# A change to a kernel

A Trainium2 kernel in Tile for eight cores. Each change is traced through the code before it is run; then its result is given, and at the end why.

## The inputs

From the reference program:

~~~python
kernel_name = 'mk_xattn_ffn_d1_seqx_r4_3e3110'
~~~

The reference program's inputs, by name, type and shape, before any split over the cores:

~~~text
x: bfloat16 [1, 2048, 256]
ctx_1024: bfloat16 [1, 1601, 256]
L0_xattn_Wq: bfloat16 [256, 256]
L0_xattn_bq: bfloat16 [256]
L0_xattn_Wk: bfloat16 [256, 256]
L0_xattn_bk: bfloat16 [256]
L0_xattn_Wv: bfloat16 [256, 256]
L0_xattn_bv: bfloat16 [256]
L0_xattn_Wo: bfloat16 [256, 256]
L0_xattn_bo: bfloat16 [256]
L0_ffn_W_in: bfloat16 [256, 1024]
L0_ffn_b_in: bfloat16 [1024]
L0_ffn_W_out: bfloat16 [1024, 256]
L0_ffn_b_out: bfloat16 [256]
~~~

## The kernel

This version passes the check below.

~~~python
import numpy as np
import ml_dtypes
from concourse import bass, bass_isa, library_config, mybir
from concourse.libnrt import PhysicalAddress
from concourse.replica_groups import get_dma_mask_from_physical, logical_to_physical_core_id
F32 = mybir.dt.float32
F32R = mybir.dt.float32r
BF = mybir.dt.bfloat16
ALU = mybir.AluOpType
ACT = mybir.ActivationFunctionType
AX = mybir.AxisListType
I16 = mybir.dt.int16
L=2048
def slot_freqs(s):
    if s:
        return [(s+128*k,kind,2.0) for k in range(16) for kind in (0,1)]
    o=[(128*k,0,1.0 if k in(0,8) else 2.0) for k in range(9)]+[(128*k,1,2.0) for k in range(1,8)]
    return o+[(64+128*k,kind,2.0) for k in range(8) for kind in (0,1)]
def make_tables():
    t1=np.arange(128); t2=np.arange(16)
    F1=np.zeros((128,128)); F1inv=np.zeros((128,128))
    for s in range(64):
        if s==0:
            F1[:,0]=1; F1[:,1]=(-1.0)**t1
            F1inv[0]=1; F1inv[1]=(-1.0)**t1
        else:
            F1[:,2*s]=np.cos(2*np.pi*s*t1/128); F1[:,2*s+1]=-np.sin(2*np.pi*s*t1/128)
            F1inv[2*s]=np.cos(2*np.pi*s*t1/128); F1inv[2*s+1]=-np.sin(2*np.pi*s*t1/128)
    G=np.zeros((8,128,2,2,128))
    TA=np.zeros((8,128,2,2,16))
    CT=np.zeros((8,128,2,2,128))
    AB=np.zeros((8,128,2,2,2,16))
    G1=np.zeros((8,128,2,2,8,8)); G2=np.zeros((8,128,2,2,8,8))
    tau1=np.arange(16); tau2=np.arange(128)
    for r in range(8):
        for g in range(2):
            for sl in range(4):
                s=8*r+4*g+sl
                for i,(f,kind,c) in enumerate(slot_freqs(s)):
                    p=32*sl+i
                    w=2*np.pi*f/L
                    for R in range(8):
                        for tp in range(2):
                            th=w*(2*R+tp)
                            k0=16*R+8*g+2*sl
                            if s==0:
                                comp=0 if f%128==0 else 1
                                G[r,k0+comp,g,tp,p]=np.cos(th) if kind==0 else -np.sin(th)
                            elif kind==0:
                                G[r,k0,g,tp,p]=np.cos(th); G[r,k0+1,g,tp,p]=np.sin(th)
                            else:
                                G[r,k0,g,tp,p]=-np.sin(th); G[r,k0+1,g,tp,p]=np.cos(th)
                    CT[r,p,g,0]=np.cos(w*tau2); CT[r,p,g,1]=np.sin(w*tau2)
                    C=np.cos(128*w*tau1); S=np.sin(128*w*tau1)
                    cc=c/L/256
                    if kind==0:
                        TA[r,p,g,0]=cc*C; TA[r,p,g,1]=-cc*S
                    else:
                        sg=1.0 if f<1024 else -1.0
                        TA[r,p,g,0]=sg*cc*S; TA[r,p,g,1]=sg*cc*C
                    AB[r,p,g,0,0]=C; AB[r,p,g,0,1]=-S
                    AB[r,p,g,1,0]=S; AB[r,p,g,1,1]=C
                    for R in range(8):
                        for lp in range(2):
                            th=w*(2*R+lp); ct,st=np.cos(th)*c/L,np.sin(th)*c/L
                            re1,re2=(ct,-st) if kind==0 else (-st,-ct)
                            im1,im2=(st,ct) if kind==0 else (ct,-st)
                            if s==0:
                                comp=0 if f%128==0 else 1
                                G1[r,p,g,lp,R,2*sl+comp]=re1; G2[r,p,g,lp,R,2*sl+comp]=re2
                            else:
                                G1[r,p,g,lp,R,2*sl]=re1; G2[r,p,g,lp,R,2*sl]=re2
                                G1[r,p,g,lp,R,2*sl+1]=im1; G2[r,p,g,lp,R,2*sl+1]=im2
    return F1,F1inv,G,TA,CT,AB,G1,G2
def r11(a):
    u = np.ascontiguousarray(np.asarray(a, np.float32)).view(np.uint32)
    u = (u + np.uint32(0x7FF) + ((u >> np.uint32(12)) & np.uint32(1))) & np.uint32(0xFFFFF000)
    return u.view(np.float32)
def input_shard_spec():
    return {
        "L0_ffn_W_in": (None, ("core_a", "core_b", "hbm")),
        "L0_ffn_W_out": (("core_a", "core_b", "hbm"), None),
    }
def kernel(tc, ins, outs):
    nc = tc.nc
    F1, F1inv, G, TA, CT, ABT, G1, G2 = make_tables()
    bf = lambda a: np.ascontiguousarray(a, dtype=np.float32).astype(ml_dtypes.bfloat16)
    c_f1 = nc.inline_tensor(r11(F1), name="c_f1")
    sel = np.tile(np.eye(16, dtype=np.float32), (8, 1))
    c_id = nc.inline_tensor(np.concatenate([np.eye(128, dtype=np.float32), sel], 1), name="c_id")
    F1invp = F1inv.reshape(8, 2, 8, 128).transpose(1, 0, 2, 3).reshape(128, 128)
    c_f1inv = nc.inline_tensor(bf(F1invp), name="c_f1inv")
    rows = np.zeros((8, 3, 128), np.float32)
    rows[0, 0] = F1[100]
    rows[:, 1:] = F1[:100].sum(0)
    rows[0, 1] += F1[100]
    c_f1r = nc.inline_tensor(r11(rows[:, 0]), name="c_f1r")
    hi = bf(rows.reshape(8, 384))
    lo = bf(rows.reshape(8, 384) - hi.astype(np.float32))
    c_row = nc.inline_tensor(np.stack([hi, lo], 1), name="c_row")
    Gv = G.reshape(8, 8, 2, 8, 2, 2, 128)
    Gn = np.stack([Gv[:, :, g, :, g] for g in range(2)], 0)
    Gn = Gn.transpose(1, 4, 2, 3, 0, 5).reshape(8, 128, 256)
    c_g = nc.inline_tensor(r11(Gn), name="c_g")
    c_pf = nc.inline_tensor(
        np.concatenate(
            [r11(CT.reshape(8, 128, 512)), TA.reshape(8, 128, 64), ABT.reshape(8, 128, 128)], 2
        ).astype(np.float32),
        name="c_pf",
    )
    WC = CT.transpose(0, 4, 2, 3, 1).reshape(8, 128, 512)
    c_pb = nc.inline_tensor(
        bf(np.concatenate([WC, G1.reshape(8, 128, 256), G2.reshape(8, 128, 256)], 2)), name="c_pb"
    )
    x, ctx, out = ins["x"], ins["ctx_1024"], outs[0]
    w = lambda n: ins["L0_xattn_" + n]
    ff = lambda n: ins["L0_ffn_" + n]
    pid = nc.sync.partition_id()
    with (
        tc.sbuf_pool(name="sb", bufs=1) as sb,
        tc.psum_pool(name="psw", bufs=1) as psw,
    ):
        T = lambda shape, dt, name: sb.tile(shape, dt, name=name)
        xt = T([128, 2, 256], BF, "xt")
        ct = T([128, 2, 256], BF, "ct")
        f1 = T([128, 128], F32R, "f1")
        g_r = T([128, 2, 128], F32R, "g_r")
        pf = T([128, 704], F32R, "pf")
        pb = T([128, 1024], BF, "pb")
        cid = T([128, 144], F32, "cid")
        f1inv = T([128, 128], BF, "f1inv")
        wq = T([128, 2, 256], BF, "wq")
        wk = T([128, 2, 256], BF, "wk")
        wv = T([128, 2, 256], BF, "wv")
        wo = T([128, 2, 256], BF, "wo")
        wi = T([128, 2, 128], BF, "wi")
        wu = T([128, 256], BF, "wu")
        f1k = T([101, 128], F32R, "f1k")
        prow = T([128, 3, 128], BF, "prow")
        brow = T([128, 3, 256], BF, "brow")
        binr = T([8, 128], BF, "binr")
        bo_b = T([128, 256], BF, "bo_b")
        bout_b = T([128, 256], BF, "bout_b")
        dk = T([128, 2, 256], F32R, "dk")
        dq = T([128, 2, 256], F32R, "dq")
        dv = T([128, 2, 258], BF, "dv")
        dw = T([128, 8, 512], BF, "dw")
        dc = T([128, 128], F32, "dc")
        da = T([128, 2, 258], BF, "da")
        dm1 = T([128, 8], F32, "dm1")
        dm2 = T([128, 8], F32, "dm2")
        do = T([128, 8, 2, 256], BF, "do")
        ident, sel16 = cid[:, 0:128], cid[:, 128:144]
        ct_r = pf[:, 0:512].rearrange("p (g x t) -> p g x t", g=2, x=2)
        ta = pf[:, 512:576].bitcast(F32).rearrange("p (g f) -> p g f", g=2)
        abt = pf[:, 576:704].bitcast(F32).rearrange("p (g a f) -> p g a f", g=2, a=2)
        wc = pb[:, 0:512].rearrange("t (g x p) -> t g x p", g=2, x=2)
        g1 = pb[:, 512:768].rearrange("p (g f) -> p g f", g=2)
        g2 = pb[:, 768:1024].rearrange("p (g f) -> p g f", g=2)
        eps = T([128, 1], F32, "eps")
        scr = T([128, 8], F32, "scr")
        orow = T([128, 128], BF, "orow")
        ones_f = T([128, 128], F32, "ones_f")
        q15 = T([128, 8], F32, "q15")
        heat = T([128, 512], BF, "heat")
        nc.vector.memset(eps[:], 1e-5)
        nc.vector.memset(heat[:], 0.0)
        nc.vector.memset(brow[:], 0.0)
        nc.vector.memset(prow[:], 0.0)
        nc.vector.memset(orow[:], 0.0)
        nc.vector.memset(orow[0:1, 0:1], 128.0)
        with tc.manual_schedule(), tc.collective(
            replica_groups=[list(range(8))],
            shared_outs=[dk[:], dq[:], dv[:], dw[:], dc[:], da[:], dm1[:], dm2[:], do[:]],
            sems=16,
        ) as cc:
            sems = iter(list(cc.sems))
            def send(dst, src, **kw):
                sem = next(sems)
                inc = cc.remote_dma_broadcast_einops(dst, src, remote_sem=sem, **kw)
                cc.wait_inc(sem, inc, acquire=[dst])
            E1 = dict(rearrange="R (S g p) c -> S (R p) g c", sizes={"g": 2, "p": 8})
            V, A, PE, PO = nc.vector, nc.scalar, nc.tensor, nc.gpsimd
            mm = PE.matmul
            def warm(n):
                for _ in range(n):
                    mm(p_heat[:], lhsT=heat[:, 0:128], rhs=heat[:], start=True, stop=True)
            dyn = lambda t: t[bass.ds(pid, 1), :, :].rearrange("o p f -> (o p) f")
            wld = lambda n: w(n).rearrange("(k p) c -> p k c", p=128)
            xv = x.rearrange("o (p s) c -> p (o s c)", s=16)
            cv = ctx[0, 0:1600, :].rearrange("(p s) c -> p (s c)", s=16)
            nc.sync.dma_start(out=xt[:].rearrange("p a c -> p (a c)"), in_=xv[:, bass.ds(pid * 512, 512)])
            nc.sync.dma_start(out=ct[0:100, :, :].rearrange("p a c -> p (a c)"), in_=cv[:, bass.ds(pid * 512, 512)])
            nc.sync.dma_start(out=f1k[100:101, :].bitcast(F32), in_=c_f1r[bass.ds(pid, 1), :])
            nc.sync.dma_start(
                out=prow[0:2, :, :].rearrange("o a f -> o (a f)"),
                in_=c_row[bass.ds(pid, 1), :, :].rearrange("o p f -> (o p) f"),
            )
            nc.sync.dma_start(out=pf[:, 0:576].bitcast(F32), in_=dyn(c_pf)[:, 0:576])
            nc.sync.dma_start(out=g_r[:].rearrange("p g f -> p (g f)").bitcast(F32), in_=dyn(c_g))
            nc.sync.dma_start(out=wv[:], in_=wld("Wv"))
            nc.sync.dma_start(out=wo[:], in_=wld("Wo"))
            nc.sync.dma_start(out=wu[:], in_=ff("W_out")[:, :])
            nc.scalar.dma_start(out=f1[:].bitcast(F32), in_=c_f1[:, :])
            nc.scalar.dma_start(out=f1k[0:100, :].bitcast(F32), in_=c_f1[0:100, :])
            nc.scalar.dma_start(out=cid[:], in_=c_id[:, :])
            nc.scalar.dma_start(out=wk[:], in_=wld("Wk"))
            nc.scalar.dma_start(out=wq[:], in_=wld("Wq"))
            PO.dma_start(out=ct[100:101, 0, :], in_=ctx[0, 1600:1601, :])
            for i, n in ((1, "bk"), (0, "bq")):
                PO.dma_start(out=brow[0:2, i, :], in_=w(n)[:].partition_broadcast(2))
            PO.dma_start(out=brow[0:2, 2, :], in_=w("bv")[:].partition_broadcast(2))
            V.memset(ones_f[:], 1.0)
            V.memset(q15[:], 1.0 / 32767.0)
            A.activation(scr[:, 0:1], eps[:], ACT.Sqrt)
            p_heat = psw.tile([128, 512], F32, name="p_heat")
            warm(10)
            st = T([128, 2, 6], F32, "st")
            mv = T([128, 2, 2], F32, "mv")
            sd = T([128, 2], F32, "sd")
            rs = T([128, 2], F32, "rs")
            h = [T([128, 256], F32R, f"h{t}") for t in range(2)]
            ctr = [T([101 - t, 256], F32R, f"ctr{t}") for t in range(2)]
            wkr = T([128, 2, 256], F32R, "wkr")
            wqr = T([128, 2, 256], F32R, "wqr")
            cfr = [T([128, 2, 128], F32R, f"cfr{t}") for t in range(2)]
            uk = [T([128, 256], F32R, f"uk{t}") for t in range(2)]
            hfr = [T([128, 2, 128], F32R, f"hfr{t}") for t in range(2)]
            uq = [T([128, 256], F32R, f"uq{t}") for t in range(2)]
            cfb = T([128, 2, 2, 128], BF, "cfb")
            gb = T([128, 2, 128], BF, "gb")
            idb = T([128, 128], BF, "idb")
            idr = T([128, 128], F32R, "idr")
            woc = T([128, 2, 258], BF, "woc")
            def root(tp):
                A.activation(sd[:, tp : tp + 1], mv[:, tp, 1:2], ACT.Sqrt, bias=eps[:], scale=1.0)
            def norm(tp):
                V.tensor_scalar(
                    out=h[tp][:], in0=xt[:, tp, :], scalar1=mv[:, tp, 0:1], scalar2=rs[:, tp : tp + 1],
                    op0=ALU.subtract, op1=ALU.mult,
                )
            PO.tensor_copy(wkr[:], wk[:])
            PO.tensor_copy(wqr[:], wq[:])
            PO.tensor_copy(idb[:], ident)
            PO.memset(woc[:, :, 256:258], 0.0)
            V.bn_stats(st[:, 0, :], xt[:, 0, :])
            V.bn_aggr(mv[:, 0, :], st[:, 0, :])
            root(0)
            A.copy(ctr[0][:], ct[0:101, 0, :])
            V.bn_stats(st[:, 1, :], xt[:, 1, :])
            V.reciprocal(rs[:, 0:1], sd[:, 0:1])
            V.bn_aggr(mv[:, 1, :], st[:, 1, :])
            root(1)
            A.copy(ctr[1][:], ct[0:100, 1, :])
            norm(0)
            V.reciprocal(rs[:, 1:2], sd[:, 1:2])
            norm(1)
            with tc.psum_pool(name="ps1", bufs=1) as ps1:
                PP = lambda shape, name: ps1.tile(shape, F32, name=name)
                p_uk = [PP([128, 256], f"p_uk{t}") for t in range(2)]
                p_uq = [PP([128, 256], f"p_uq{t}") for t in range(2)]
                p_cf = [PP([128, 2, 128], f"p_cf{t}") for t in range(2)]
                p_hf0 = PP([128, 2, 128], "p_hf0")
                p_hf = [p_hf0, p_cf[0]]
                def dft_x(tp):
                    for dh in range(2):
                        mm(
                            p_hf[tp][:, dh, :], lhsT=h[tp][:, dh * 128 : dh * 128 + 128], rhs=f1[:],
                            start=True, stop=True,
                        )
                    V.tensor_copy(hfr[tp][:], p_hf[tp][:])
                def dft_c(tp):
                    for dh in range(2):
                        mm(
                            p_cf[tp][:, dh, :], lhsT=ctr[tp][:, dh * 128 : dh * 128 + 128],
                            rhs=(f1k[:], f1[0:100, :])[tp], start=True, stop=True,
                        )
                    A.copy(cfr[tp][:], p_cf[tp][:])
                def project(p, tp, src, wr, dst, cp):
                    for dh in range(2):
                        mm(p[tp][:], lhsT=src[tp][:, dh, :], rhs=wr[:, dh, :], start=False, stop=dh == 1)
                    cp(dst[tp][:], p[tp][:])
                def sendkq(d, u, tp):
                    send(d[64 * tp : 64 * tp + 64], u[tp][:], **E1)
                def bias_q(tp):
                    mm(p_uq[tp][:], lhsT=orow[:], rhs=brow[:, 0, :], start=True, stop=False)
                def bias_k(tp):
                    mm(p_uk[tp][:], lhsT=prow[:, 1 + tp, :], rhs=brow[:, 1, :], start=True, stop=False)
                dft_c(0)
                dft_x(0)
                dft_c(1)
                bias_k(0)
                bias_k(1)
                project(p_uk, 0, cfr, wkr, uk, A.copy)
                sendkq(dk, uk, 0)
                dft_x(1)
                project(p_uk, 1, cfr, wkr, uk, A.copy)
                sendkq(dk, uk, 1)
                bias_q(0)
                bias_q(1)
                project(p_uq, 0, hfr, wqr, uq, V.tensor_copy)
                sendkq(dq, uq, 0)
                project(p_uq, 1, hfr, wqr, uq, A.copy)
                sendkq(dq, uq, 1)
                warm(1)
                for tp in range(2):
                    V.tensor_copy(cfb[:, :, tp, :], cfr[tp][:].bitcast(F32))
                PO.memset(wi[:, 0, 0:2], 0.0)
                nm = T([128, 2], F32, "nm")
                PO.memset(pf[:, 576:578].bitcast(F32), 0.0)
                PO.memset(pb[:, 0:2], 0.0)
                PO.tensor_copy(gb[:], g_r[:].bitcast(F32))
                PO.tensor_copy(idr[:], ident)
                PO.tensor_scalar(out=nm[:], in0=mv[:, :, 0], scalar1=-1.0, scalar2=None, op0=ALU.mult)
                nc.sync.dma_start(out=wi[:], in_=ff("W_in").rearrange("(k p) c -> p k c", p=128))
                nc.sync.dma_start(out=pf[:, 576:704].bitcast(F32), in_=dyn(c_pf)[:, 576:704])
                nc.sync.dma_start(out=pb[:], in_=dyn(c_pb))
                nc.sync.dma_start(out=bo_b[:], in_=w("bo")[:].partition_broadcast(128))
                nc.sync.dma_start(out=bout_b[:], in_=ff("b_out")[:].partition_broadcast(128))
                nc.sync.dma_start(out=f1inv[:], in_=c_f1inv[:, :])
                nc.sync.dma_start(out=binr[:], in_=ff("b_in").rearrange("(j p) -> j p", p=128))
            with tc.psum_pool(name="ps", bufs=1) as ps:
                def P(shape, name, dt=F32, tag="A", bufs=5):
                    return ps.tile(shape, dt, name=name, tag=tag, bufs=bufs)
                wos = T([128, 2], F32, "wos")
                wom = T([128, 2], F32, "wom")
                vfb = T([128, 2, 256], BF, "vfb")
                wsrc = T([128, 256], BF, "wsrc")
                bcol = T([128, 8], F32, "bcol")
                wmine = T([128, 512], BF, "wmine")
                am = T([128, 2], F32, "am")
                sc = T([128, 2], F32, "sc")
                isc = T([128, 2], F32, "isc")
                wtmp = T([128, 2, 256], I16, "wtmp")
                wib = T([128, 256], BF, "wib")
                def scale_w(i, src):
                    V.tensor_reduce(out=am[:, i : i + 1], in_=src, axis=AX.X, op=ALU.max, apply_absolute_value=True)
                    V.tensor_scalar(
                        out=isc[:, i : i + 1], in0=am[:, i : i + 1], scalar1=1e-8, scalar2=1.0 / 127.0,
                        op0=ALU.max, op1=ALU.mult,
                    )
                    V.reciprocal(sc[:, i : i + 1], isc[:, i : i + 1])
                def quant_w(eng, i, src, dst):
                    eng.tensor_scalar(
                        out=wtmp[:, i, :], in0=src, scalar1=sc[:, i : i + 1], scalar2=None, op0=ALU.mult
                    )
                    eng.tensor_scalar(
                        out=dst, in0=wtmp[:, i, :], scalar1=isc[:, i : i + 1], scalar2=None, op0=ALU.mult
                    )
                scale_w(1, wu[:])
                V.reduce_sum(wos[:], wo[:], axis=AX.X)
                quant_w(PO, 1, wu[:], wmine[:, 256:512])
                zk = T([128, 2, 256], F32, "zk")
                pq = T([128, 2], F32, "pq")
                junk = T([128, 2, 256], F32, "junk")
                taq = T([128, 2, 32], F32R, "taq")
                p_vf = [P([128, 256], f"p_vf{ch}") for ch in range(2)]
                def values(ch):
                    for dh in range(2):
                        mm(
                            p_vf[ch][:], lhsT=wv[:, dh, ch * 128 : ch * 128 + 128],
                            rhs=cfb[:, dh].rearrange("p t f -> p (t f)"), start=dh == 0, stop=False,
                        )
                    mm(
                        p_vf[ch][:], lhsT=brow[:, 2, ch * 128 : ch * 128 + 128],
                        rhs=prow[:, 1:3, :].rearrange("p t f -> p (t f)"), start=False, stop=True,
                    )
                values(0)
                for g in range(2):
                    p = P([128, 256], f"p_zk{g}")
                    mm(p[:], lhsT=g_r[:, g, :], rhs=dk[:, g, :], start=True, stop=True)
                    A.copy(zk[:, g, :], p[:])
                values(1)
                A.copy(vfb[:, 0, :], p_vf[0][:])
                A.copy(vfb[:, 1, :], p_vf[1][:])
                p_zq = []
                for g in range(2):
                    p = P([128, 256], f"p_zq{g}")
                    mm(p[:], lhsT=g_r[:, g, :], rhs=dq[:, g, :], start=True, stop=True)
                    p_zq.append(p)
                warm(3)
                p_c = P([16, 128], "p_c", tag="S", bufs=2)
                for g in range(2):
                    V.tensor_tensor_reduce(
                        out=junk[:, g, :], in0=p_zq[g][:], in1=zk[:, g, :], scale=1.0, scalar=0.0,
                        op0=ALU.mult, op1=ALU.add, accum_out=pq[:, g : g + 1],
                    )
                    if g == 0:
                        A.activation(taq[:, g, :], ta[:, g, :], ACT.Copy, scale=pq[:, g : g + 1])
                    else:
                        V.tensor_scalar(
                            out=taq[:, g, :], in0=ta[:, g, :], scalar1=pq[:, g : g + 1], scalar2=None, op0=ALU.mult
                        )
                    for xx in range(2):
                        mm(
                            p_c[:], lhsT=taq[:, g, xx * 16 : xx * 16 + 16], rhs=ct_r[:, g, xx, :],
                            start=g == 0 and xx == 0, stop=g == 1 and xx == 1,
                        )
                p_wt = P([128, 256], "p_wt", dt=BF, tag="S", bufs=2)
                for k in range(2):
                    PE.transpose(p_wt[:, k * 128 : k * 128 + 128], wi[:, k, :], idb[:])
                V.tensor_scalar(out=wom[:], in0=wos[:], scalar1=1.0 / 256, scalar2=None, op0=ALU.mult)
                V.tensor_scalar(out=woc[:, :, 256], in0=wos[:], scalar1=1.0 / 256, scalar2=None, op0=ALU.mult)
                V.tensor_scalar(
                    out=woc[:, 0, 0:256], in0=wo[:, 0, :], scalar1=wom[:, 0:1], scalar2=None, op0=ALU.subtract
                )
                cpart = T([16, 128], F32, "cpart")
                A.copy(cpart[:], p_c[:])
                A.copy(wsrc[:], p_wt[:])
                send(dc[:], cpart[:], repeat="R p c -> S (R p) c")
                V.tensor_scalar(
                    out=woc[:, 1, 0:256], in0=wo[:, 1, :], scalar1=wom[:, 1:2], scalar2=None, op0=ALU.subtract
                )
                uv = [T([128, 258], BF, f"uv{t}") for t in range(2)]
                for tp in range(2):
                    p_uv = P([128, 258], f"p_uv{tp}")
                    for ch in range(2):
                        mm(
                            p_uv[:], lhsT=vfb[:, ch, tp * 128 : tp * 128 + 128], rhs=woc[:, ch, :],
                            start=ch == 0, stop=ch == 1,
                        )
                    A.copy(uv[tp][:], p_uv[:])
                    send(dv[64 * tp : 64 * tp + 64], uv[tp][:], **E1)
                bom = T([128, 2], F32, "bom")
                boc = T([128, 256], F32, "boc")
                xc = T([128, 2, 258], F32R, "xc")
                A.activation(junk[:, 0, :], bo_b[:], ACT.Copy, scale=1.0 / 256, accum_out=bom[:, 0:1])
                A.mul(bom[:, 1:2], bom[:, 0:1], -1.0)
                scale_w(0, wsrc[:])
                V.tensor_scalar(out=wtmp[:, 0, :], in0=wsrc[:], scalar1=sc[:, 0:1], scalar2=None, op0=ALU.mult)
                A.activation(wib[:], wtmp[:, 0, :], ACT.Copy, scale=isc[:, 0:1])
                A.activation(boc[:], bo_b[:], ACT.Identity, bias=bom[:, 1:2], scale=1.0)
                warm(2)
                p_s = P([16, 128], "p_s", tag="S", bufs=2)
                mm(p_s[:], lhsT=sel16, rhs=dc[:], start=True, stop=True)
                m16 = T([16, 16], F32, "m16")
                wrk = T([16, 128], F32, "wrk")
                corr = T([16, 128], F32, "corr")
                mblk = T([16, 2, 16, 8], F32, "mblk")
                diag = cid[0:16, 0:16].unsqueeze(2).to_broadcast([16, 16, 8])
                warm(2)
                p_ca = P([128, 128], "p_ca")
                p_cb = P([128, 128], "p_cb")
                V.max(m16[:, 0:8], p_s[:])
                PO.tensor_tensor(
                    out=mblk[:, 0], in0=m16[:, 0:8].unsqueeze(1).to_broadcast([16, 16, 8]), in1=diag, op=ALU.mult
                )
                PO.memset(xc[:, :, 257:258].bitcast(F32), 0.0)
                PO.load_library(library_config._reserved_4)
                V.match_replace(wrk[:], m16[:, 0:8], p_s[:], -3.0e38)
                V.max(m16[:, 8:16], wrk[:])
                V.tensor_tensor(
                    out=mblk[:, 1], in0=m16[:, 8:16].unsqueeze(1).to_broadcast([16, 16, 8]), in1=diag, op=ALU.mult
                )
                A.copy(corr[:], p_s[:])
                A.activation(scr[0:16, 1:2], corr[0:16, 0:1], ACT.Exp, scale=0.0)
                zv = T([128, 2, 258], BF, "zv")
                p_zv = [P([128, 258], f"p_zv{g}") for g in range(2)]
                mm(p_ca[:], lhsT=ones_f[0:16, :], rhs=mblk[:, 0].rearrange("k a b -> k (a b)"), start=True, stop=True)
                p_ct = P([128, 16], "p_ct", tag="S", bufs=2)
                PE.transpose(p_ct[:], corr[:], ident[0:16, 0:16])
                mm(p_cb[:], lhsT=ones_f[0:16, :], rhs=mblk[:, 1].rearrange("k a b -> k (a b)"), start=True, stop=True)
                top = T([128, 16], F32, "top")
                wr2 = T([128, 256], F32, "wr2")
                nmax = T([128, 1], F32, "nmax")
                ex = T([128, 16], F32, "ex")
                V.max(top[:, 0:8], p_ca[:])
                V.match_replace(wr2[:, 0:128], top[:, 0:8], p_ca[:], -3.0e38)
                def residual(lp):
                    V.scalar_tensor_tensor(
                        out=xc[:, lp, 0:256], in0=xt[:, lp, :], scalar=nm[:, lp : lp + 1], in1=boc[:],
                        op0=ALU.add, op1=ALU.add,
                    )
                V.tensor_copy(wr2[:, 128:256], p_cb[:])
                A.mul(nmax[:], top[:, 0:1], -1.0)
                A.activation(ex[:], p_ct[:], ACT.Exp, bias=nmax[:], scale=1.0)
                p_wb = P([128, 256], "p_wb", dt=BF)
                for g in range(2):
                    mm(p_zv[g][:], lhsT=gb[:, g, :], rhs=dv[:, g, :], start=True, stop=True)
                for k in range(2):
                    PE.transpose(p_wb[:, k * 128 : k * 128 + 128], wib[:, k * 128 : k * 128 + 128], idb[:])
                p_bi = P([128, 8], "p_bi", dt=BF, tag="S", bufs=2)
                PE.transpose(p_bi[:], binr[:], idb[0:8, 0:8])
                A.copy(bcol[:], p_bi[:])
                for g in range(2):
                    A.copy(zv[:, g, :], p_zv[g][:])
                A.activation(xc[:, :, 256:257], mv[:, :, 0:1], ACT.Identity, bias=bom[:, 0:1], scale=1.0)
                A.copy(wmine[:, 0:256], p_wb[:])
                V.max(top[:, 8:16], wr2[:])
                wts = T([128, 16], BF, "wts")
                zrow = T([128, 1], F32, "zrow")
                V.scalar_tensor_tensor(
                    out=wts[:], in0=p_ct[:], scalar=top[:, 14:15], in1=ex[:], op0=ALU.is_ge, op1=ALU.mult,
                    accum_out=zrow[:],
                )
                residual(0)
                warm(2)
                p_gw = P([128, 2, 32], "p_gw", tag="S", bufs=2)
                for g in range(2):
                    for xx in range(2):
                        mm(p_gw[:, g, xx * 16 : xx * 16 + 16], lhsT=wc[:, g, xx, :], rhs=wts[:], start=True, stop=True)
                p_z = P([128, 1], "p_z", tag="S", bufs=2)
                mm(p_z[:], lhsT=ones_f[:], rhs=zrow[:], start=True, stop=True)
                warm(2)
                prod = T([128, 4, 32], F32, "prod")
                ab = T([128, 2, 2], F32, "ab")
                ltmp = T([128, 2, 128], BF, "ltmp")
                lz = T([128, 2, 128], BF, "lz")
                ag = T([128, 2, 258], BF, "ag")
                rz = T([128, 1], F32, "rz")
                def spec(g, a):
                    V.tensor_tensor_reduce(
                        out=prod[:, 2 * a + g, :], in0=p_gw[:, g, :], in1=abt[:, g, a, :], scale=1.0, scalar=0.0,
                        op0=ALU.mult, op1=ALU.add, accum_out=ab[:, g, a : a + 1],
                    )
                def lmat(g):
                    V.scalar_tensor_tensor(
                        out=lz[:, g, :], in0=g2[:, g, :], scalar=ab[:, g, 1:2], in1=ltmp[:, g, :],
                        op0=ALU.mult, op1=ALU.add,
                    )
                spec(0, 0)
                spec(1, 0)
                A.activation(ltmp[:, 1, :], g1[:, 1, :], ACT.Copy, scale=ab[:, 1, 0:1])
                spec(0, 1)
                V.tensor_scalar(out=ltmp[:, 0, :], in0=g1[:, 0, :], scalar1=ab[:, 0, 0:1], scalar2=None, op0=ALU.mult)
                spec(1, 1)
                lmat(0)
                lmat(1)
                residual(1)
                for g in range(2):
                    p_ag = P([128, 258], f"p_ag{g}")
                    mm(p_ag[:], lhsT=lz[:, g, :], rhs=zv[:, g, :], start=True, stop=True)
                    if g == 1:
                        V.tensor_copy(ag[:, g, :], p_ag[:])
                    else:
                        A.copy(ag[:, g, :], p_ag[:])
                    send(
                        da[64 * g : 64 * g + 64], ag[:, g, :], rearrange="R (l S p) c -> S (R p) l c",
                        sizes={"l": 2, "p": 8},
                    )
                send(dw[:], wmine[:], repeat="R p c -> S p R c")
                A.activation(scr[:, 2:3], ag[:, 0, 0:1], ACT.Sqrt, scale=0.0)
                p_x2 = [P([128, 258], f"p_x2{lp}") for lp in range(2)]
                p_x2b = [P([128, 256], f"p_x2b{lp}", tag="S", bufs=2) for lp in range(2)]
                for lp in range(2):
                    mm(p_x2[lp][:], lhsT=idr[:], rhs=xc[:, lp, :], start=True, stop=False)
                    mm(p_x2b[lp][:], lhsT=idr[:], rhs=xc[:, lp, 0:256], start=True, stop=False)
                warm(1)
                f1z = T([128, 128], BF, "f1z")
                V.reciprocal(rz[:], p_z[:])
                V.tensor_scalar(out=f1z[:], in0=f1inv[:], scalar1=rz[:], scalar2=None, op0=ALU.mult)
                ss = T([128, 2], F32, "ss")
                amx = T([128, 2], F32, "amx")
                for lp in range(2):
                    mm(p_x2[lp][:], lhsT=f1z[:], rhs=da[:, lp, :], start=False, stop=True)
                    mm(p_x2b[lp][:], lhsT=f1z[:], rhs=da[:, lp, 0:256], start=False, stop=True)
                for lp in range(2):
                    A.activation(junk[:, lp, :], p_x2[lp][:, 0:256], ACT.Square, accum_out=ss[:, lp : lp + 1])
                    V.tensor_reduce(
                        out=amx[:, lp : lp + 1], in_=p_x2b[lp][:], axis=AX.X, op=ALU.max, apply_absolute_value=True
                    )
                warm(6)
                sd2 = T([128, 2], F32, "sd2")
                r2 = T([128, 2], F32, "r2")
                A.activation(sd2[:], ss[:], ACT.Sqrt, bias=eps[:], scale=1.0 / 256)
                A.activation(scr[:, 3:4], sd2[:, 0:1], ACT.Gelu, scale=0.0)
                rx = T([128, 2], F32, "rx")
                V.reciprocal(rx[:], amx[:])
                am1 = T([128, 1], F32, "am1")
                V.tensor_tensor_reduce(
                    out=scr[:, 4:6], in0=sd2[:], in1=rx[:], scale=-32767.0, scalar=-32767.0 * 1e8, op0=ALU.mult,
                    op1=ALU.max, accum_out=am1[:],
                )
                V.reciprocal(r2[:], sd2[:])
                def amax_send(am, dm, name):
                    every = T([128, 1], F32, name + "e")
                    PO.partition_all_reduce(every[:], am[:], channels=128, reduce_op=bass_isa.ReduceOp.max)
                    send(dm[:], every[:], repeat="R p c -> S p (R c)")
                def amax_get(dm, name):
                    s = T([128, 1], F32, name + "s")
                    inv = T([128, 1], F32, name + "inv")
                    V.reduce_max(inv[:], dm[:], axis=AX.X)
                    V.reciprocal(s[:], inv[:])
                    return s, inv
                h2 = T([128, 2, 256], F32, "h2")
                def scale_h2(lp):
                    V.tensor_scalar(
                        out=h2[:, lp, :], in0=p_x2[lp][:, 0:256], scalar1=r2[:, lp : lp + 1], scalar2=None, op0=ALU.mult
                    )
                amax_send(am1, dm1, "m1")
                scale_h2(0)
                scale_h2(1)
                p_ht = [P([128, 256], f"p_ht{ch}") for ch in range(2)]
                for lp in range(2):
                    for ch in range(2):
                        PE.transpose(p_ht[ch][:, lp * 128 : lp * 128 + 128], h2[:, lp, ch * 128 : ch * 128 + 128], ident)
                inv1, s1 = amax_get(dm1, "m1")
                warm(3)
                htmp = T([128, 2, 256], I16, "htmp")
                hq = T([128, 2, 256], BF, "hq")
                V.tensor_scalar(out=htmp[:, 0, :], in0=p_ht[0][:], scalar1=s1[:], scalar2=None, op0=ALU.mult)
                A.activation(htmp[:, 1, :], p_ht[1][:], ACT.Copy, scale=s1[:])
                V.tensor_scalar(out=hq[:, 0, :], in0=htmp[:, 0, :], scalar1=inv1[:], scalar2=None, op0=ALU.mult)
                V.tensor_scalar(
                    out=hq[:, 1, 0:128], in0=htmp[:, 1, 0:128], scalar1=inv1[:], scalar2=None, op0=ALU.mult
                )
                A.activation(hq[:, 1, 128:256], htmp[:, 1, 128:256], ACT.Copy, scale=inv1[:])
                hid = T([128, 8, 256], BF, "hid")
                am2 = T([128, 8], F32, "am2")
                for jt in range(8):
                    p_h = P([128, 256], f"p_h{jt}")
                    for ch in range(2):
                        mm(
                            p_h[:], lhsT=dw[:, jt, ch * 128 : ch * 128 + 128], rhs=hq[:, ch, :],
                            start=ch == 0, stop=ch == 1,
                        )
                    A.activation(hid[:, jt, :], p_h[:], ACT.Gelu, bias=bcol[:, jt : jt + 1], scale=1.0)
                    V.tensor_reduce(
                        out=am2[:, jt : jt + 1], in_=hid[:, jt, :], axis=AX.X, op=ALU.max,
                        apply_absolute_value=True,
                    )
                warm(4)
                am2m = T([128, 1], F32, "am2m")
                V.tensor_tensor_reduce(
                    out=junk[:, 0, 0:8], in0=am2[:], in1=q15[:], scale=1.0, scalar=1e-8 / 32767, op0=ALU.mult,
                    op1=ALU.max, accum_out=am2m[:],
                )
                amax_send(am2m, dm2, "m2")
                xb2 = T([128, 2, 256], F32, "xb2")
                x2m = T([128, 2], F32, "x2m")
                for lp in range(2):
                    V.tensor_copy(x2m[:, lp : lp + 1], p_x2[lp][:, 256:257])
                    V.scalar_tensor_tensor(
                        out=xb2[:, lp, :], in0=p_x2[lp][:, 0:256], scalar=x2m[:, lp : lp + 1], in1=bout_b[:],
                        op0=ALU.add, op1=ALU.add,
                    )
                warm(3)
                s2, inv2 = amax_get(dm2, "m2")
                warm(2)
                hdq = T([128, 8, 2, 128], BF, "hdq")
                hdt = T([128, 8, 2, 128], I16, "hdt")
                hidv = hid[:].rearrange("p j (l t) -> p j l t", l=2)
                p_o = [P([128, 256], f"p_o{lp}") for lp in range(2)]
                def round_v(lp, a, b):
                    V.tensor_scalar(
                        out=hdt[:, a:b, lp, :], in0=hidv[:, a:b, lp, :], scalar1=s2[:], scalar2=None, op0=ALU.mult
                    )
                def cast_v(lp, a, b):
                    V.tensor_copy(hdq[:, a:b, lp, :], hdt[:, a:b, lp, :])
                def ffn2(lp, order):
                    for n, jt in enumerate(order):
                        mm(p_o[lp][:], lhsT=hdq[:, jt, lp, :], rhs=dw[:, jt, 256:512], start=n == 0, stop=n == 7)
                def finish(lp):
                    V.scalar_tensor_tensor(
                        out=do[:, 0, lp, :], in0=p_o[lp][:], scalar=inv2[:], in1=xb2[:, lp, :],
                        op0=ALU.mult, op1=ALU.add,
                    )
                def quant_a(lp, a, b):
                    A.activation(hdt[:, a:b, lp, :], hidv[:, a:b, lp, :], ACT.Copy, scale=s2[:])
                    A.copy(hdq[:, a:b, lp, :], hdt[:, a:b, lp, :])
                quant_a(0, 6, 8)
                quant_a(1, 4, 8)
                round_v(0, 0, 1)
                round_v(0, 1, 3)
                cast_v(0, 0, 1)
                cast_v(0, 1, 3)
                round_v(0, 3, 6)
                round_v(1, 0, 4)
                cast_v(0, 3, 6)
                cast_v(1, 0, 4)
                ffn2(0, (0, 1, 2, 6, 7, 3, 4, 5))
                ffn2(1, range(8))
                ov = out.rearrange("o (p r l) c -> (o p) r l c", r=8, l=2)
                for lp in range(2):
                    finish(lp)
                arrived = [[next(sems) for lp in range(2)] for far in range(2)]
                for arm in tc.SwitchCoreId([mybir.EngineType.Pool, mybir.EngineType.SP], n=128):
                    node = arm.node_id_4
                    me = arm.logical % 8
                    phys = lambda r: logical_to_physical_core_id(arm.logical - me + r, node)
                    masks = [get_dma_mask_from_physical(phys(r), phys(0)) for r in range(1, 8)]
                    peer = PhysicalAddress.from_phys(phys(0), node_id=node)
                    if me:
                        for lp in range(2):
                            cc.remote_dma(
                                do[:, me, lp, :], do[:, 0, lp, :], remote_sem=arrived[me // 4][lp], pid=peer.pnc,
                                routing_id=peer.rid, dma_engine_mask=masks[me - 1],
                            )
                    else:
                        for lp in range(2):
                            nc.sync.dma_start(out=ov[:, 0, lp, :], in_=do[:, 0, lp, :])
                        for lp in range(2):
                            for far in range(2):
                                lo, hi = max(4 * far, 1), 4 * far + 4
                                total = sum(bin(masks[r - 1]).count("1") for r in range(lo, hi))
                                cc.wait_inc(arrived[far][lp], total, acquire=[do[:, lo:hi, lp, :]])
                        for far, lp in ((0, 0), (1, 0), (0, 1), (1, 1)):
                            rs_ = slice(max(4 * far, 1), 4 * far + 4)
                            nc.sync.dma_start(out=ov[:, rs_, lp, :], in_=do[:, rs_, lp, :])
~~~

## The check

Each version is built for the chip and then run in the instruction-level simulator with its race detector on. The run must end, and the outputs must be finite and agree with the reference within bounds. A version can fail by a data race, a semaphore race, a deadlock, NaN or inf, wrong values, a read of memory that it has not written, or a refusal by the build. The simulator fills memory that was never written with NaN and refuses most reads of bytes that still belong to an earlier tile. Tile gives a tile its slot at its first write; tiles of one tag take their slots in the order in which the code first writes them, while other ready work may be reordered; a deadlock over slots is found when the kernel is built.

## Change 1, to the kernel above

~~~diff
--- before.py
+++ after.py
@@ -89,12 +89,13 @@
     sel = np.tile(np.eye(16, dtype=np.float32), (8, 1))
     c_id = nc.inline_tensor(np.concatenate([np.eye(128, dtype=np.float32), sel], 1), name="c_id")
     F1invp = F1inv.reshape(8, 2, 8, 128).transpose(1, 0, 2, 3).reshape(128, 128)
-    c_f1inv = nc.inline_tensor(bf(F1invp), name="c_f1inv")
     rows = np.zeros((8, 3, 128), np.float32)
     rows[0, 0] = F1[100]
     rows[:, 1:] = F1[:100].sum(0)
     rows[0, 1] += F1[100]
-    c_f1r = nc.inline_tensor(r11(rows[:, 0]), name="c_f1r")
+    c_f1k = nc.inline_tensor(
+        r11(np.concatenate([np.tile(F1[:100], (8, 1, 1)), rows[:, :1]], 1)), name="c_f1k"
+    )
     hi = bf(rows.reshape(8, 384))
     lo = bf(rows.reshape(8, 384) - hi.astype(np.float32))
     c_row = nc.inline_tensor(np.stack([hi, lo], 1), name="c_row")
@@ -104,13 +105,21 @@
     c_g = nc.inline_tensor(r11(Gn), name="c_g")
     c_pf = nc.inline_tensor(
         np.concatenate(
-            [r11(CT.reshape(8, 128, 512)), TA.reshape(8, 128, 64), ABT.reshape(8, 128, 128)], 2
+            [r11(CT.reshape(8, 128, 512)), TA.reshape(8, 128, 64)], 2
         ).astype(np.float32),
         name="c_pf",
     )
     WC = CT.transpose(0, 4, 2, 3, 1).reshape(8, 128, 512)
+    abt_bits = np.ascontiguousarray(ABT.reshape(8, 128, 128), dtype=np.float32).view(ml_dtypes.bfloat16)
     c_pb = nc.inline_tensor(
-        bf(np.concatenate([WC, G1.reshape(8, 128, 256), G2.reshape(8, 128, 256)], 2)), name="c_pb"
+        np.concatenate(
+            [
+                bf(np.concatenate([WC, G1.reshape(8, 128, 256), G2.reshape(8, 128, 256)], 2)),
+                np.tile(bf(F1invp), (8, 1, 1)), abt_bits,
+            ],
+            2,
+        ).view(np.float32),
+        name="c_pb",
     )
     x, ctx, out = ins["x"], ins["ctx_1024"], outs[0]
     w = lambda n: ins["L0_xattn_" + n]
@@ -125,10 +134,9 @@
         ct = T([128, 2, 256], BF, "ct")
         f1 = T([128, 128], F32R, "f1")
         g_r = T([128, 2, 128], F32R, "g_r")
-        pf = T([128, 704], F32R, "pf")
-        pb = T([128, 1024], BF, "pb")
+        pf = T([128, 576], F32R, "pf")
+        pb = T([128, 1408], BF, "pb")
         cid = T([128, 144], F32, "cid")
-        f1inv = T([128, 128], BF, "f1inv")
         wq = T([128, 2, 256], BF, "wq")
         wk = T([128, 2, 256], BF, "wk")
         wv = T([128, 2, 256], BF, "wv")
@@ -153,7 +161,8 @@
         ident, sel16 = cid[:, 0:128], cid[:, 128:144]
         ct_r = pf[:, 0:512].rearrange("p (g x t) -> p g x t", g=2, x=2)
         ta = pf[:, 512:576].bitcast(F32).rearrange("p (g f) -> p g f", g=2)
-        abt = pf[:, 576:704].bitcast(F32).rearrange("p (g a f) -> p g a f", g=2, a=2)
+        f1inv = pb[:, 1024:1152]
+        abt = pb[:, 1152:1408].bitcast(F32).rearrange("p (g a f) -> p g a f", g=2, a=2)
         wc = pb[:, 0:512].rearrange("t (g x p) -> t g x p", g=2, x=2)
         g1 = pb[:, 512:768].rearrange("p (g f) -> p g f", g=2)
         g2 = pb[:, 768:1024].rearrange("p (g f) -> p g f", g=2)
@@ -172,13 +181,16 @@
         with tc.manual_schedule(), tc.collective(
             replica_groups=[list(range(8))],
             shared_outs=[dk[:], dq[:], dv[:], dw[:], dc[:], da[:], dm1[:], dm2[:], do[:]],
-            sems=16,
+            sems=12,
         ) as cc:
             sems = iter(list(cc.sems))
-            def send(dst, src, **kw):
-                sem = next(sems)
-                inc = cc.remote_dma_broadcast_einops(dst, src, remote_sem=sem, **kw)
-                cc.wait_inc(sem, inc, acquire=[dst])
+            sent = []
+            def send(dst, src, more=False, **kw):
+                sem = sent[0][0] if sent else next(sems)
+                sent.append((sem, cc.remote_dma_broadcast_einops(dst, src, remote_sem=sem, **kw), dst))
+                if not more:
+                    cc.wait_inc(sem, sum(s[1] for s in sent), acquire=[s[2] for s in sent])
+                    sent.clear()
             E1 = dict(rearrange="R (S g p) c -> S (R p) g c", sizes={"g": 2, "p": 8})
             V, A, PE, PO = nc.vector, nc.scalar, nc.tensor, nc.gpsimd
             mm = PE.matmul
@@ -191,18 +203,17 @@
             cv = ctx[0, 0:1600, :].rearrange("(p s) c -> p (s c)", s=16)
             nc.sync.dma_start(out=xt[:].rearrange("p a c -> p (a c)"), in_=xv[:, bass.ds(pid * 512, 512)])
             nc.sync.dma_start(out=ct[0:100, :, :].rearrange("p a c -> p (a c)"), in_=cv[:, bass.ds(pid * 512, 512)])
-            nc.sync.dma_start(out=f1k[100:101, :].bitcast(F32), in_=c_f1r[bass.ds(pid, 1), :])
+            nc.sync.dma_start(out=f1k[:].bitcast(F32), in_=dyn(c_f1k))
             nc.sync.dma_start(
                 out=prow[0:2, :, :].rearrange("o a f -> o (a f)"),
                 in_=c_row[bass.ds(pid, 1), :, :].rearrange("o p f -> (o p) f"),
             )
-            nc.sync.dma_start(out=pf[:, 0:576].bitcast(F32), in_=dyn(c_pf)[:, 0:576])
+            nc.sync.dma_start(out=pf[:].bitcast(F32), in_=dyn(c_pf))
             nc.sync.dma_start(out=g_r[:].rearrange("p g f -> p (g f)").bitcast(F32), in_=dyn(c_g))
             nc.sync.dma_start(out=wv[:], in_=wld("Wv"))
             nc.sync.dma_start(out=wo[:], in_=wld("Wo"))
             nc.sync.dma_start(out=wu[:], in_=ff("W_out")[:, :])
             nc.scalar.dma_start(out=f1[:].bitcast(F32), in_=c_f1[:, :])
-            nc.scalar.dma_start(out=f1k[0:100, :].bitcast(F32), in_=c_f1[0:100, :])
             nc.scalar.dma_start(out=cid[:], in_=c_id[:, :])
             nc.scalar.dma_start(out=wk[:], in_=wld("Wk"))
             nc.scalar.dma_start(out=wq[:], in_=wld("Wq"))
@@ -281,7 +292,7 @@
                         mm(p[tp][:], lhsT=src[tp][:, dh, :], rhs=wr[:, dh, :], start=False, stop=dh == 1)
                     cp(dst[tp][:], p[tp][:])
                 def sendkq(d, u, tp):
-                    send(d[64 * tp : 64 * tp + 64], u[tp][:], **E1)
+                    send(d[64 * tp : 64 * tp + 64], u[tp][:], more=tp == 0, **E1)
                 def bias_q(tp):
                     mm(p_uq[tp][:], lhsT=orow[:], rhs=brow[:, 0, :], start=True, stop=False)
                 def bias_k(tp):
@@ -307,17 +318,14 @@
                     V.tensor_copy(cfb[:, :, tp, :], cfr[tp][:].bitcast(F32))
                 PO.memset(wi[:, 0, 0:2], 0.0)
                 nm = T([128, 2], F32, "nm")
-                PO.memset(pf[:, 576:578].bitcast(F32), 0.0)
                 PO.memset(pb[:, 0:2], 0.0)
                 PO.tensor_copy(gb[:], g_r[:].bitcast(F32))
                 PO.tensor_copy(idr[:], ident)
                 PO.tensor_scalar(out=nm[:], in0=mv[:, :, 0], scalar1=-1.0, scalar2=None, op0=ALU.mult)
                 nc.sync.dma_start(out=wi[:], in_=ff("W_in").rearrange("(k p) c -> p k c", p=128))
-                nc.sync.dma_start(out=pf[:, 576:704].bitcast(F32), in_=dyn(c_pf)[:, 576:704])
-                nc.sync.dma_start(out=pb[:], in_=dyn(c_pb))
+                nc.sync.dma_start(out=pb[:].bitcast(F32), in_=dyn(c_pb))
                 nc.sync.dma_start(out=bo_b[:], in_=w("bo")[:].partition_broadcast(128))
                 nc.sync.dma_start(out=bout_b[:], in_=ff("b_out")[:].partition_broadcast(128))
-                nc.sync.dma_start(out=f1inv[:], in_=c_f1inv[:, :])
                 nc.sync.dma_start(out=binr[:], in_=ff("b_in").rearrange("(j p) -> j p", p=128))
             with tc.psum_pool(name="ps", bufs=1) as ps:
                 def P(shape, name, dt=F32, tag="A", bufs=5):
@@ -420,7 +428,7 @@
                             start=ch == 0, stop=ch == 1,
                         )
                     A.copy(uv[tp][:], p_uv[:])
-                    send(dv[64 * tp : 64 * tp + 64], uv[tp][:], **E1)
+                    send(dv[64 * tp : 64 * tp + 64], uv[tp][:], more=tp == 0, **E1)
                 bom = T([128, 2], F32, "bom")
                 boc = T([128, 256], F32, "boc")
                 xc = T([128, 2, 258], F32R, "xc")
@@ -472,7 +480,7 @@
                         op0=ALU.add, op1=ALU.add,
                     )
                 V.tensor_copy(wr2[:, 128:256], p_cb[:])
-                A.mul(nmax[:], top[:, 0:1], -1.0)
+                V.tensor_scalar(out=nmax[:], in0=top[:, 0:1], scalar1=-1.0, scalar2=None, op0=ALU.mult)
                 A.activation(ex[:], p_ct[:], ACT.Exp, bias=nmax[:], scale=1.0)
                 p_wb = P([128, 256], "p_wb", dt=BF)
                 for g in range(2):
@@ -530,13 +538,10 @@
                 for g in range(2):
                     p_ag = P([128, 258], f"p_ag{g}")
                     mm(p_ag[:], lhsT=lz[:, g, :], rhs=zv[:, g, :], start=True, stop=True)
-                    if g == 1:
-                        V.tensor_copy(ag[:, g, :], p_ag[:])
-                    else:
-                        A.copy(ag[:, g, :], p_ag[:])
+                    A.copy(ag[:, g, :], p_ag[:])
                     send(
                         da[64 * g : 64 * g + 64], ag[:, g, :], rearrange="R (l S p) c -> S (R p) l c",
-                        sizes={"l": 2, "p": 8},
+                        sizes={"l": 2, "p": 8}, more=g == 0,
                     )
                 send(dw[:], wmine[:], repeat="R p c -> S p R c")
                 A.activation(scr[:, 2:3], ag[:, 0, 0:1], ACT.Sqrt, scale=0.0)
@@ -548,7 +553,7 @@
                 warm(1)
                 f1z = T([128, 128], BF, "f1z")
                 V.reciprocal(rz[:], p_z[:])
-                V.tensor_scalar(out=f1z[:], in0=f1inv[:], scalar1=rz[:], scalar2=None, op0=ALU.mult)
+                V.tensor_scalar(out=f1z[:], in0=f1inv, scalar1=rz[:], scalar2=None, op0=ALU.mult)
                 ss = T([128, 2], F32, "ss")
                 amx = T([128, 2], F32, "amx")
                 for lp in range(2):
~~~

### Trace

1. The hunks in order.
- `c_f1inv` and `c_f1r` go; `c_f1k` holds 101 rows per core.
- `c_pf` drops to 576 columns. `c_pb` gains F1inv and ABT bits and is viewed as float32.
- `pf` is [128,576] and `pb` is [128,1408]; the tile `f1inv` becomes a slice of `pb`, and `abt` moves from `pf` to `pb`.
- `sems=16` becomes `sems=12`; `send` gains `more` and pairs transfers on one semaphore.
- The loads of `f1k`, `pf` and `pb` become one DMA each; the scalar-queue `f1k` load, the `f1inv` load and the second `pf` load with its memset go.
- `more=tp == 0` for dk, dq and dv, and `more=g == 0` for da.
- `nmax` moves from `A.mul` to `V.tensor_scalar`; the g=1 copy of `p_ag` moves from V to A.
- `in0=f1inv[:]` becomes `in0=f1inv`.

2. `c_f1k`. `np.tile(F1[:100], (8, 1, 1))` is (8,100,128) and `rows[:, :1]` is (8,1,128), so axis 1 joins to (8,101,128). Row 100 is F1[100] for core 0 and zero for the others, as `c_f1r` was. `r11` casts to float32 and works per element, so rows 0..99 equal the old `c_f1[0:100]`. `dyn(c_f1k)` gives [101,128], matching `f1k = T([101, 128], F32R, "f1k")`. `dyn` is defined before the call, and `pid` belongs to `nc.sync`, the issuing engine. The slowest dimension is 101, a prime, so by the Trainium skill's DMA page (on how many engines a DMA uses) an HWDGE copy runs on one engine. That costs speed; 101 runs of 512 bytes are far below its descriptor limit. Both readers, `f1k[:]` in `dft_c(0)` and no other, come after. Closed.

3. `c_pf` and `pf`. 512+64 = 576 columns, loaded whole by `in_=dyn(c_pf)`. `ct_r` reads 0:512 and `ta` reads 512:576. Nothing printed still names columns 576:704: the memset and second load are removed and `abt` is redefined. Closed.

4. `c_pb` layout. In bf16 elements: WC 512, G1 256, G2 256, F1inv 128, ABT bits 256, in all 1408, or 2816 bytes per row. `abt_bits` comes from a contiguous (8,128,128) float32 array and so is (8,128,256). The last axis is contiguous after the concatenation, and `.view(np.float32)` gives (8,128,704). `pb[:].bitcast(F32)` halves 1408 to 704, so both DMA sides are [128,704] float32 and no cast is asked of the sync queue.

5. Does the F32 view of bf16 pairs create NaN bits? The exponent of each float32 word lies in its upper bf16, which is a finite cosine or table value; the ABT words are true floats. Neither can be NaN. The low halves of ABT might look like bf16 NaN, but `abt` is read only through `.bitcast(F32)`.

6. Slices. `f1inv = pb[:, 1024:1152]` matches 512+256+256 = 1024. `abt = pb[:, 1152:1408].bitcast(F32)` starts at byte 2304, a multiple of 4, and has 128 floats; `(g a f)` with g=2, a=2 gives f=32, the same split as before over ABT's (2,2,2,16). Can the bitcast change element size? The passing code shows only F32R to F32, of equal size, so this use is new. Offset 1152, row 1408 and length 256 all halve evenly, so the view is representable; the Trainium skill's SBUF page on operand alignment asks only for an element-aligned start, which holds. The builder's own bitcast is not printed, and a small risk of refusal stays.

7. Who writes the new bytes before they are read? `nc.sync.dma_start(out=pb[:].bitcast(F32), ...)` writes all 2816 bytes, with `PO.memset(pb[:, 0:2], 0.0)` before it on overlapping bytes. `spec` reads `abt` and `f1z` reads `f1inv`, both later in the text and through the same tile, so the tracked dependency covers them. `f1inv` is now an access pattern, and its only use was changed to `in0=f1inv`. V reads it as bf16 from SBUF, with shape [128,128] matching `f1z`. Closed.

8. Semaphore count. Sends now take dk 1, dq 1, dc 1, dv 1, da 1, dw 1, dm1 1, dm2 1 = 8. `arrived` takes 2×2 = 4. The sum is 12, equal to `sems=12`; the old code took 12+4 = 16.

9. `send` by hand. dk, tp=0: `sent` is empty, `next(sems)` gives s0, one entry is kept and no wait is issued. dk, tp=1: `sent[0][0]` is s0, a second entry is added, the wait is for inc0+inc1 with both halves acquired, then `sent.clear()`. dq repeats on s1. dc has `more=False`: s2, one entry, the old behaviour. dv pairs on s3, da on s4, then dw on s5. Does another send fall inside an open pair? Between the two dk sends there are only `dft_x(1)` and `project`; between the dq sends one `project`; the dv and da loops hold nothing else. `dw` follows the closed da pair. No pair mixes tensors.

10. Can the sum be met too early? The Trainium skill's DMA page warns that two DMAs in flight on one semaphore can fill each other's count. That harms a wait on a part of the total. Here the only wait on s0 is for the sum of both incs, so every engine's completion of both transfers from all senders is needed. No intermediate wait remains, and no later send uses s0. The kernel's tail already waits on a sum, `total`, from several remote DMAs on one semaphore. Closed.

11. Does the moved wait expose a reader or hang? `dk` is first read by the `p_zk` matmul, `dq` by `p_zq`, `dv` by `p_zv`, `da` by the `f1z` matmul; all are after the closing send of their pair. The acquired slices 0:64 and 64:128 cover the tile. No core's second half needs a peer's first half: `uk[1]` comes from local `cfr` and `wkr`, `uv[1]` from `vfb` and `woc`, and `ag[:, 1, :]` from `lz` and `zv`. No cross-core cycle arises. The sources `uk[0]`/`uk[1]`, the two `uv` tiles and the two `ag` slices are disjoint, so the first transfer's source is not overwritten.

12. `nmax` on V. Both operands are F32 in SBUF, and `top[:, 0:8]` comes from an earlier `V.max`. The Trainium skill's Vector page says same-engine order alone does not make a read-after-write safe; Tile inserts the needed waits for tile accesses. The neighbour before it, `V.tensor_copy(wr2[:, 128:256], p_cb[:])`, waits on the `p_cb` matmul, which needs `mblk[:, 1]` from V earlier and not `nmax`. The next consumer, A's `ex`, waits on V. There is no cycle.

13. `p_ag` g=1 on A. ScalarE may read PSUM and write bf16 to SBUF. The A queue then runs copy 0, copy 1 and the Sqrt warm-up; copy 1 waits on a matmul whose inputs `lz` and `zv` are done by V and A before it. The slot of `p_ag1` is freed by A's read instead of V's; later tiles `p_x2` wait only on that. No engine ahead of it depends on `p_x2`. Closed.

14. The tables keep their values, the semaphore count is exact, and each pair waits for its full total. The riskiest new access is `abt` through a bitcast from bf16 to float32, closed by the aligned offset 1152 and the one full-row DMA into `pb`. What remains open is the unprinted builder's handling of that bitcast and of a two-entry `acquire` list. The forecast is a pass.

Verdict before the run: it passes the check (chance of passing: 84 in 100).

### Result

The version passed the check.

## Why change 1 passed

A near version produced NaN or inf:

~~~text
concourse.bass_interp.WorkerFailure: Worker process crashed during simulation: 4 (exit code 1), 5 (exit code 1), 6 (exit code 1)
Worker 4 raised bass_rust.NonfiniteError: c_pb has 32 nan elements, 0.01775568181818182%
(The other workers' errors are in this exception's `raised`, and on stderr.)
~~~

From that version to this one:

~~~diff
--- before.py
+++ after.py
@@ -119,5 +119,5 @@
             ],
             2,
-        ),
+        ).view(np.float32),
         name="c_pb",
     )
@@ -324,5 +324,5 @@
                 PO.tensor_scalar(out=nm[:], in0=mv[:, :, 0], scalar1=-1.0, scalar2=None, op0=ALU.mult)
                 nc.sync.dma_start(out=wi[:], in_=ff("W_in").rearrange("(k p) c -> p k c", p=128))
-                nc.sync.dma_start(out=pb[:], in_=dyn(c_pb))
+                nc.sync.dma_start(out=pb[:].bitcast(F32), in_=dyn(c_pb))
                 nc.sync.dma_start(out=bo_b[:], in_=w("bo")[:].partition_broadcast(128))
                 nc.sync.dma_start(out=bout_b[:], in_=ff("b_out")[:].partition_broadcast(128))
~~~

The change packs float32 table `ABT` into the bf16 tile `pb`: `abt_bits` views each float32 as two bf16 elements. The lower half is arbitrary mantissa bits, and some halves read as a bf16 NaN although the float32 is finite. That is where the change could most easily break.

Two lines keep it right: `.view(np.float32)` makes `c_pb` a float32 constant of 704 columns, and `nc.sync.dma_start(out=pb[:].bitcast(F32), in_=dyn(c_pb))` moves it under that type. Each word is then either a true `ABT` float or a pair whose upper bf16 is a finite table value, so none is NaN.

The near version lacked exactly these two views, and its message is "c_pb has 32 nan elements, 0.01775568181818182%". That share makes the total 180224 = 128 × 1408, one core's slice counted in bf16. So, by the message, the simulator judges finiteness in the type of the access; likely it is the DMA's read, which the message does not name. The bytes are the same in both versions. A plain copy of equal types would likely carry them unchanged on a chip (not run).

The paired sends hold by the code: each pair declares the sum of both counts on its semaphore, `cc.wait_inc` itself holds no engine, and this core's later readers of both acquired halves wait for that sum; 8 + 4 semaphores fill `sems=12`.

The trace in hindsight. The forecast was right. Step 5 decided it by finding every float32 word finite, and step 4 supplied the DMA's view. Step 5's added reason, that `abt` "is read only through `.bitcast(F32)`", does not suffice: the lines that differ leave that reader alone, and the near version still failed, so the DMA's type matters.

Step 1 is false in saying that the load of `pb` becomes one DMA: it was one before, and only its contents and type change. Step 2 is false in "Both readers": `f1k[:]` has one, in `dft_c(0)`. Step 13 is false in "`p_x2` wait only on that": tag "A" has five slots, and with `p_ag0` and `p_ag1` holding two, the `p_x2` tiles can take slots left by `p_zv` and `p_wb`.

The pass settles step 14's doubts about the bf16-to-float32 bitcast and the two-entry `acquire`.

To carry over. When float32 bits are packed into a bf16 constant, check the type under which the DMA reads that constant as well as the type of the final reader, since a finite float32 can hold a half that reads as a bf16 NaN.
